# A change to a kernel

A Trainium2 kernel in raw Bass. Each change is traced through the code before it is run; then its result is given, and at the end why.

## The inputs

The reference program's inputs, by name, type and shape:

~~~text
L0_attn_x: float32 [2, 4096, 512]
L0_attn_wq: float32 [512, 512]
L0_attn_wk: float32 [512, 512]
L0_attn_wv: float32 [512, 512]
L0_attn_wo: float32 [512, 512]
L0_attn_wg1: float32 [512, 128]
L0_attn_wg2: float32 [128, 512]
L0_attn_norm_w: float32 [512]
L0_ffn_W_r: float32 [512, 512]
L0_ffn_W_k: float32 [512, 512]
L0_ffn_W_v: float32 [512, 512]
L0_ffn_mu_r: float32 [512]
L0_ffn_mu_k: float32 [512]
L0_c: float32 [2, 512]
L0_wmod: float32 [512, 3072]
~~~

## The kernel

This version passes the check below. Parts that the changes do not touch are left out, as marked.

~~~python
import concourse.bass as bass
from concourse import mybir
from contextlib import ExitStack
F32 = mybir.dt.float32
F32R = mybir.dt.float32r
I32 = mybir.dt.int32
ALU = mybir.AluOpType
ACT = mybir.ActivationFunctionType
P = 128
B, T, E = 2, 4096, 512
H = 4
KT = E // P
TB = 256
NC = TB // P
NB = B * T // TB
BPB = NB // B
G = H * NC
# ... lines 18 to 23 left out
XS = 4
def adaln_kernel(nc, x, wq, wk, wv, wo, wg1, wg2, norm_w, W_r, W_k, W_v, mu_r, mu_k, c, wmod, out):
    xf = x.rearrange("b t e -> (b t) e")
    of = out.rearrange("b t e -> (b t) e")
    x2d = nc.dram_tensor("x2_scratch", (B * T, E), F32, kind="Internal").ap()
    def sb(ctx, name, shape, dt=F32):
        return ctx.enter_context(nc.sbuf_tensor(name, shape, dt))
    def sem(ctx, name):
        return ctx.enter_context(nc.semaphore(name))
    def wait(eng, s, value):
        if not isinstance(value, int) or value > 0:
            eng.wait_ge(s, value)
    with ExitStack() as top:
        bank = [top.enter_context(nc.psum_tensor(f"bank{n}", [P, 512], F32)) for n in range(6)]
        lvl2 = top.enter_context(nc.psum_tensor("lvl2", [P, 1024], F32))
        lbank = [lvl2[:, 0:512], lvl2[:, 512:1024]]
        ident = sb(top, "ident", [P, P])
        flags = sb(top, "flags", [P, NB + 1])
        mhalf = sb(top, "mhalf", [P, NC])
        scl = [sb(top, f"scl{n}", [P, NB, KT]) for n in range(2)]
        sft = [sb(top, f"sft{n}", [P, NB, KT]) for n in range(2)]
        gab = sb(top, "gab", [P, 2 * B, E])
# ... lines 46 to 64 stand in the diff
        "stat": sem(ctx, f"{name}_stat"), "var": sem(ctx, f"{name}_var"), "ve_ready": sem(ctx, f"{name}_ve_ready"),
        "rstd": sem(ctx, f"{name}_rstd"), "xn_ready": sem(ctx, f"{name}_xn_ready"),
    }
def slot(n):
    return bass.ds(n % XS, 1)
# ... lines 70 to 73 left out
def ln_load(sp, ln, src, n, par):
    sp.dma_start(ln["xs"][:, slot(n), :].rearrange("p a (c e) -> p (a c) e", c=NC),
                 src[rows(n), :].rearrange("(c p) e -> p c e", p=P)).then_inc(ln["x_in"][par], 16)
def ln_stats(dve, ln, n, half, par):
    dve.wait_ge(ln["x_in"][par], 16 * (half + 1))
    for ch in range(NC):
        last = dve.bn_stats(ln["st"][:, ch, :], chunk(ln, n, ch))
    last.then_inc(ln["stat"], 1)
def ln_var(dve, ln, n):
    for ch in range(NC):
        last = dve.bn_aggr(ln["mv"][:, ch, :], ln["st"][:, ch, :])
    last.then_inc(ln["var"], 1)
    dve.wait_ge(ln["var"], n + 1)
    dve.tensor_scalar(ln["ve"][:, :], ln["mv"][:, :, 1], EPS, None, ALU.add).then_inc(ln["ve_ready"], 1)
def ln_rstd(pool, ln, mhalf, n):
    pool.wait_ge(ln["ve_ready"], n + 1)
    pool.tensor_tensor(out=ln["rs"][:, :], in0=ln["ve"][:, :], in1=mhalf[:, :], op=ALU.pow).then_inc(ln["rstd"], 1)
def ln_apply(dve, ln, n):
    dve.wait_ge(ln["rstd"], n + 1)
    for ch in range(NC):
        last = dve.tensor_scalar(ln["xn"][:, ch, :], chunk(ln, n, ch), ln["mv"][:, ch, 0:1], ln["rs"][:, ch:ch + 1],
                                 ALU.subtract, ALU.mult)
    last.then_inc(ln["xn_ready"], 1)
def setup(nc, sb, sem, wait, env):
    bank, lvl2, ident, flags, mhalf, masks = (env[n] for n in ("bank", "lvl2", "ident", "flags", "mhalf", "masks"))
    scl, sft, gab, W, ln = (env[n] for n in ("scl", "sft", "gab", "W", "ln1"))
# ... lines 100 to 106 stand in the diff
        raw = {n: sb(ctx, f"raw_{n}", [P, KT, E]) for n in "qkvo"}
        raw["g1"] = sb(ctx, "raw_g1", [P, KT, P])
        raw["g2"] = sb(ctx, "raw_g2", [P, 1, E])
        vrows = sb(ctx, "vrows", [(B + 3) * KT, P])
        cT, nw = env["vec"][:, 0:B * KT], env["vec"][:, B * KT:(B + 1) * KT]
        csig = sb(ctx, "csig", [P, B * KT])
# ... lines 113 to 115 left out
        sel = sb(ctx, "sel", [B, B, P])
        mrow = sb(ctx, "mrow", [B, 6, E])
        gmag = sb(ctx, "gmag", [B, 2, E])
# ... lines 119 to 121 left out
        small_in, vec_turned, vec_sb = (sem(ctx, n) for n in ("small_in", "vec_turned", "vec_sb"))
        mod_in = [sem(ctx, f"mod_in{n}") for n in range(6)]
        raw_in = {n: sem(ctx, f"raw_in_{n}") for n in ("q", "k", "v", "o", "g1", "g2")}
        sig_ready, silu_ready, mod_ready, row_sb, cols_ready, gate_rows, gates_spread = (
            sem(ctx, n) for n in ("sig_ready", "silu_ready", "mod_ready", "row_sb", "cols_ready", "gate_rows", "gates_spread"))
        const_set, step_pool = sem(ctx, "const_set"), sem(ctx, "step_pool")
# ... lines 128 to 148 stand in the diff
                act.activation(csig[:, :], cT, ACT.Sigmoid).then_inc(sig_ready, 1)
                def mod_row(n):
                    act.wait_ge(mod_ready, n + 1)
                    act.copy(mrow[:, ORDER[n], :], bank[n][0:B, :]).then_inc(row_sb, 1)
                def high(name):
                    if name == "o":
                        act.wait_ge(wo_centred, 1)
                    else:
                        act.wait_ge(raw_in[name], 16)
                    act.copy(W[name][0][:, :, :], raw[name][:, :, :]).then_inc(hi_done, 1)
                high("q")
                mod_row(0)
                mod_row(1)
                high("k")
# ... lines 163 to 177 stand in the diff
                pool.memset(maskf[:, :, :], 1.0).then_inc(step_pool, 1)
                pool.memset(flags[:, :], 1.0).then_inc(step_pool, 1)
                pool.memset(sel[:, :, :], 1.0).then_inc(step_pool, 1)
                pool.memset(mhalf[:, :], -0.5).then_inc(step_pool, 1)
                pool.memset(mean_m[:, :], 1.0 / E).then_inc(const_set, 1)
# ... lines 183 to 185 left out
                pool.affine_select(out=sel[:, :, :], in_=sel[:, :, :], compare_op=ALU.is_equal, fill=0.0,
                                   base=0, pattern=[[-1, B], [0, P]], channel_multiplier=1).then_inc(const_set, 1)
# ... lines 188 to 198 left out
            @block.vector
            def _(dve):
                dve.wait_ge(vec_turned, 1)
# ... lines 202 to 211 stand in the diff
                    dve.tensor_tensor(out=lo[:, :, :], in0=raw[name][:, :, :], in1=hi[:, :, :].bitcast(F32), op=ALU.subtract)
                def cols(n):
                    dve.wait_ge(cols_ready, n + 1)
                    half = mcol[:, 2 * n:2 * n + 2, :, :]
                    dve.tensor_copy(half.rearrange("p v k b -> p (v k b)"), lvl2[:, n * 2 * KT * B:(n + 1) * 2 * KT * B]).then_inc(mcopy, 1)
                    dve.wait_ge(mcopy, n + 1)
                    for b in range(B):
                        blocks = slice(b * BPB, (b + 1) * BPB)
                        dve.tensor_scalar(scl[n][:, blocks, :], mcol[:, 2 * n:2 * n + 1, :, b].to_broadcast([P, BPB, KT]),
                                          1.0, None, ALU.add)
                        dve.tensor_copy(sft[n][:, blocks, :], mcol[:, 2 * n + 1:2 * n + 2, :, b].to_broadcast([P, BPB, KT]))
                low("q", 1)
                dve.wait_ge(raw_in["o"], 16)
# ... lines 225 to 239 stand in the diff
                    last = dve.tensor_scalar(gsgn[:, n, :], mrow[:, v, :], 0.0, 2.0, ALU.is_ge, ALU.mult)
                last.then_inc(mag, 1)
                dve.wait_ge(mag, 1)
                dve.tensor_scalar(gmag[:, :, :], gmag[:, :, :], FLOOR, None, ALU.max).then_inc(mag, 1)
# ... lines 244 to 249 stand in the diff
            @block.tensor
            def _(pe):
                pe.wait_ge(const_set, 3)
                pe.wait_ge(small_in, 64)
                n = (B + 3) * KT
                pe.transpose(bank[5][:, 0:n], vrows[:, :], ident[0:n, 0:n]).then_inc(vec_turned, 1)
                pe.wait_ge(silu_ready, 1)
                def mod_rows(n):
                    v = ORDER[n]
                    pe.wait_ge(mod_in[v], 16)
                    for k in range(KT):
# ... lines 261 to 292 stand in the diff
        hF = sb(ctx, "hF", [P, KT, TB])
        hT = [sb(ctx, f"hT_{part}", [P, KT, TB], F32R) for part in ("hi", "lo")]
        Q = [sb(ctx, f"Q{n}", [P, G, P]) for n in range(2)]
        K = [sb(ctx, f"K{n}", [P, G, P]) for n in range(2)]
        f = sb(ctx, "f", [P, G, P])
        Qo = sb(ctx, "Qo", [P, G, P // 2])
        V = [sb(ctx, f"V{n}", [P, NC, E]) for n in range(2)]
        og = [sb(ctx, f"og{n}", [P, NC, E]) for n in range(2)]
        g1 = [sb(ctx, f"g1_{part}", [P, TB], F32R) for part in ("hi", "lo")]
        eq = sb(ctx, "eq", [P, E])
        Tot = sb(ctx, "Tot", [P, G * P])
        A = sb(ctx, "A", [P, G, P])
        Kt = sb(ctx, "Kt", [P, NC, H, P])
        S = [sb(ctx, f"S{n}", [P, H, P]) for n in range(NC)]
        ogT = [sb(ctx, f"ogT_{part}", [P, NC, KT, P], F32R) for part in ("hi", "lo")]
        y = sb(ctx, "y", [P, NC, E])
        sto = sb(ctx, "sto", [P, NC, 6])
# ... lines 310 to 316 stand in the diff
        h_hi, q_sb, qodd, f_eq, f_sb, level, merged, g1_lo, ogt_lo, s_mid, s_new, og_sb, sto_s, varo, ve_o, y_sb, s_flag = (
            sem(ctx, n) for n in ("h_hi", "q_sb", "qodd", "f_eq", "f_sb", "level", "merged", "g1_lo", "ogt_lo",
                                  "s_mid", "s_new", "og_sb", "sto_s", "varo", "ve_o", "y_sb", "s_flag"))
        rstdo, h_lo, x2_sb = (sem(ctx, n) for n in ("rstdo", "h_lo", "x2_sb"))
        def run(eng, start, body):
# ... lines 322 to 324 left out
            with eng.Fori(1, NB // 2 - 1) as half:
                body(half, 0, True, True, True)
                body(half, 1, True, True, True)
            body(NB // 2 - 1, 0, True, False, True)
            body(NB // 2 - 1, 1, False, False, True)
        def level_bank(idx):
            return bank[3][:, :] if idx == 1 else lbank[idx % 2]
# ... lines 332 to 338 stand in the diff
                def body(half, par, has_next, has_next2, has_prev):
                    n = 2 * half + par
                    if has_next2:
                        wait(sp, x_out[par], 16 * half)
# ... lines 343 to 353 stand in the diff
                    wait(pool, ticked, ticks)
                    pool.tensor_tensor(out=tick[:, :], in0=mhalf[:, 0:1], in1=mhalf[:, 0:1], op=ALU.mult).then_inc(ticked, 1)
                def rstd_o(n):
                    pool.wait_ge(ve_o, n + 1)
                    pool.tensor_tensor(out=rso[:, :], in0=veo[:, :], in1=mhalf[:, :], op=ALU.pow).then_inc(rstdo, 1)
                def h_low(n):
                    wait(pool, h_hi, n + 1)
                    pool.tensor_tensor(out=hT[1][:, :, :], in0=hF[:, :, :], in1=hT[0][:, :, :].bitcast(F32),
                                       op=ALU.subtract).then_inc(h_lo, 1)
                def add(n, ch):
                    wait(pool, y_sb, 2 * n + ch + 1)
                    carry(2 * n + ch)
                    dst = xs[:, slot(n), ch * E:(ch + 1) * E].rearrange("p a e -> p (a e)")
                    pool.tensor_tensor(out=dst, in0=dst, in1=y[:, ch, :], op=ALU.add).then_inc(x2_sb, 1)
# ... lines 368 to 371 left out
                def body(half, par, has_next, has_next2, has_prev):
# ... lines 373 to 375 left out
                    if has_next2:
                        ln_rstd(pool, ln, mhalf, n + 2)
                    if has_prev:
                        add(n - 1, 0)
                    if has_next2:
                        h_low(n + 2)
                    if has_prev:
# ... lines 383 to 388 stand in the diff
            def _(act):
                def h_affine(n):
                    wait(act, h_lo, n)
                    for k in range(KT):
                        if k % 2 == 0:
                            act.wait_ge(mm["t1"], 2 * n + k // 2 + 1)
                        src = bank[5 - 5 * (k // 2)][:, (k % 2) * TB:(k % 2 + 1) * TB]
# ... lines 396 to 406 left out
                def v_copy(n, par, ch):
                    act.wait_ge(mm["v"], 2 * n + ch + 1)
                    act.copy(V[par][:, ch, :], bank[ch][:, :]).then_inc(v_sb, 1)
                def g1_high(n):
                    act.wait_ge(mm["g1"], n + 1)
                    act.copy(g1[0][:, :], bank[2][:, 0:TB]).then_inc(g1_hi, 1)
                def gate(n, par, ch):
                    wait(act, sto_s, 2 * (n - 1))
                    act.wait_ge(mm["gate"], 2 * n + ch + 1)
                    act.activation(og[par][:, ch, :], bank[ch][:, :], ACT.Sigmoid).then_inc(gate_sb, 1)
                def start():
                    for n, src in enumerate((env["W_r"], env["W_k"])):
                        act.dma_start(ffn_raw[n][:, :, :], src.rearrange("(k p) n -> p k n", p=P)).then_inc(w_in, 16)
# ... lines 420 to 430 left out
                def body(half, par, has_next, has_next2, has_prev):
                    n = 2 * half + par
                    if has_prev:
                        for ch in range(NC):
                            act.wait_ge(mm["t2"], 2 * (n - 1) + ch + 1)
                            act.copy(ogT[0][:, ch, :, :].rearrange("p k t -> p (k t)"), bank[ch][:, :]).then_inc(ogt_hi, 1)
# ... lines 437 to 444 left out
                    src = level_bank(6).rearrange("p (g t) -> p g t", g=G)
# ... lines 446 to 452 left out
                    act.copy(A[0:64, :, 64:128], level_bank(7).rearrange("p (g t) -> p g t", g=G)[0:64, :, :]).then_inc(merged_act, 1)
                    if has_next:
                        g1_high(n + 1)
                    for ch in range(NC):
                        act.wait_ge(mm["kt"], 2 * n + ch + 1)
                        act.copy(Kt[:, ch, :, :].rearrange("p h t -> p (h t)"), bank[4 + ch][:, :]).then_inc(kt_sb, 1)
# ... lines 459 to 464 left out
                for ch in range(NC):
                    act.wait_ge(mm["t2"], 2 * (NB - 1) + ch + 1)
                    act.copy(ogT[0][:, ch, :, :].rearrange("p k t -> p (k t)"), bank[ch][:, :]).then_inc(ogt_hi, 1)
            @block.vector
            def _(dve):
# ... lines 470 to 472 left out
                def q_silu(n, par, pair):
                    dve.wait_ge(q_sig, 2 * n + pair + 1)
                    dst = Q[par][:, 4 * pair:4 * pair + 4, :].rearrange("p g t -> p (g t)")
                    dve.scalar_tensor_tensor(out=dst, in0=bank[2 + pair][:, :], scalar=QSCALE, in1=dst,
                                             op0=ALU.mult, op1=ALU.mult).then_inc(q_sb, 1)
                def f_signed(n, par, pair):
                    dve.wait_ge(k_f, 2 * n + pair + 1)
                    dst = f[:, 4 * pair:4 * pair + 4, :].rearrange("p g t -> p (g t)")
                    wait(dve, f_sb, 2 * n + pair)
                    dve.tensor_scalar(eq[:, :], dst, 0.5, 2.0, ALU.is_equal, ALU.mult).then_inc(f_eq, 1)
# ... lines 483 to 485 left out
                def q_odd(n, par):
                    dve.wait_ge(f_sb, 2 * (n + 1))
                    dve.wait_ge(q_sb, 2 * (n + 1))
                    dve.tensor_tensor(out=Qo[:, :, :], in0=Q[par][:, :, 1::2], in1=f[:, :, 1::2], op=ALU.mult).then_inc(qodd, 1)
# ... lines 490 to 537 left out
                def level_merge(n, m, idx):
                    nb = 64 // m
                    dst = A[:, :, :].rearrange("p g (n two m) -> p g n two m", two=2, m=m)[:, :, :, 1, :]
                    src = level_bank(idx).rearrange("p (g n m) -> p g n m", g=G, m=m)
                    msk = masks[:, idx - 1, :].rearrange("p (n m) -> p n m", m=m).unsqueeze(1).to_broadcast([P, G, nb, m])
                    dve.copy_predicated(dst, msk, src).then_inc(merged, 1)
# ... lines 544 to 549 left out
                def start():
                    dve.memset(S[0][:, :, :], 0.0)
                    ln_stats(dve, ln, 1, 0, 1)
                    dve.wait_ge(ln["stat"], 2)
                    ln_var(dve, ln, 1)
                    h_high(0)
                    dve.wait_ge(mm["t1"], 2)
# ... lines 557 to 564 left out
                def body(half, par, has_next, has_next2, has_prev):
# ... lines 566 to 571 left out
                    dve.tensor_tensor(out=A[:, :, :], in0=lvl2[:, :].rearrange("p (g t) -> p g t", g=G),
                                      in1=ident[:, :].unsqueeze(1).to_broadcast([P, G, P]), op=ALU.mult).then_inc(merged, 1)
# ... lines 574 to 592 left out
                    if has_next2:
                        dve.wait_ge(mm["t1"], 2 * (n + 2))
# ... lines 595 to 627 left out
                    if has_prev:
# ... lines 629 to 631 left out
                run(dve, start, body)
                dve.wait_ge(sto_s, 2 * NB)
# ... lines 634 to 639 stand in the diff
            def _(pe):
                def product(dst, lhs, rhs, steps):
                    terms = [(a, b, s) for s in range(steps) for a, b in ((0, 0), (0, 1), (1, 0))]
                    for t, (a, b, s) in enumerate(terms):
                        last = pe.matmul(dst, lhs(a, s), rhs(b, s), start=(t == 0), stop=(t == len(terms) - 1))
                    return last
                def t1(n):
                    pe.wait_ge(ln["xn_ready"], n + 1)
                    for k in range(KT):
# ... lines 649 to 651 left out
                        if k % 2:
                            last.then_inc(mm["t1"], 1)
# ... lines 654 to 659 left out
                def v_rows(ch):
                    product(bank[ch][:, :], lambda a, s: hT[a][:, s, ch * P:(ch + 1) * P],
                            lambda b, s: W["v"][b][:, s, :], KT).then_inc(mm["v"], 1)
                def g1_rows():
                    product(bank[2][:, 0:TB], lambda a, s: W["g1"][a][:, s, :], lambda b, s: hT[b][:, s, :], KT).then_inc(mm["g1"], 1)
                def gate_rows(ch):
                    product(bank[ch][:, :], lambda a, s: g1[a][:, ch * P:(ch + 1) * P],
                            lambda b, s: W["g2"][b][:, s, :], 1).then_inc(mm["gate"], 1)
# ... lines 668 to 672 left out
                def wo_rows(n, ch):
                    pe.wait_ge(ogt_lo, 2 * n + ch + 1)
                    product(bank[3 - 2 * ch][:, :], lambda a, s: ogT[a][:, ch, s, :],
                            lambda b, s: W["o"][b][:, s, :], KT).then_inc(mm["wo"], 1)
# ... lines 677 to 695 left out
                def body(half, par, has_next, has_next2, has_prev):
                    n = 2 * half + par
                    q, k = Q[par], K[par]
                    def level_product(idx):
# ... lines 700 to 703 left out
                        else:
                            pe.wait_ge(level, NU * n + idx - 1)
# ... lines 706 to 717 stand in the diff
                                                     k[:, g, 64 * b:64 * b + 32], q[:, g, 64 * b + 32:64 * b + 64], start=True, stop=True)
                            else:
                                last = pe.matmul(dst[0:64, g * 64:(g + 1) * 64], k[:, g, 0:64], q[:, g, 64:128], start=True, stop=True)
# ... lines 721 to 814 left out
                pe.wait_ge(y_sb, 2 * (NB - 1))
                for ch in range(NC):
                    t2(NB - 1, (NB - 1) % 2, ch)
                for ch in range(NC):
                    pe.wait_ge(s_mid, NB)
                    if ch == 1:
                        pe.wait_ge(ogt_lo, 2 * NB)
                    wo_rows(NB - 1, ch)
def ffn(nc, sb, sem, wait, env):
    ident, flags, mhalf = (env[n] for n in ("ident", "flags", "mhalf"))
    gab, scl, sft, x2d, of = (env[n] for n in ("gab", "scl", "sft", "x2d", "of"))
    bank8 = env["bank"] + env["lbank"]
    ffn_raw, w_in = env["ffn_raw"], env["w_in"]
    mur, muk = (env["vec"][:, (B + n) * KT:(B + n + 1) * KT] for n in (1, 2))
# ... lines 829 to 837 stand in the diff
        dd = sb(ctx, "dd", [P, KT, TB])
        xk32 = sb(ctx, "xk32", [P, KT, TB])
        xr32 = sb(ctx, "xr32", [P, KT, TB])
        xk = [sb(ctx, f"xk_{part}", [P, KT, TB], F32R) for part in ("hi", "lo")]
        xr = [sb(ctx, f"xr_{part}", [P, KT, TB], F32R) for part in ("hi", "lo")]
        rl = sb(ctx, "rl", [P, KT, TB])
        ka = [sb(ctx, f"ka_{part}", [P, KT, TB], F32R) for part in ("hi", "lo")]
        r = sb(ctx, "r", [P, NC, E])
        x_out = [sem(ctx, f"fx_out{n}") for n in range(2)]
        wt, wt_hi, wt_lo = sem(ctx, "wt"), sem(ctx, "wt_hi"), sem(ctx, "wt_lo")
        mm = {n: sem(ctx, f"fmm_{n}") for n in ("t", "k", "r", "v")}
        relu, ka_hi, h_sb, r_sig, xk_hi, xr_hi = (sem(ctx, n) for n in ("relu", "ka_hi", "h_sb", "r_sig", "xk_hi", "xr_hi"))
        halo, diff, xk_f, xr_f, xk_lo, xr_lo, sq, ka_lo, rv = (
            sem(ctx, n) for n in ("halo", "diff", "xk_f", "xr_f", "xk_lo", "xr_lo", "sq", "ka_lo", "rv"))
        r_gb, x3 = (sem(ctx, n) for n in ("r_gb", "x3"))
        def run(eng, start, body):
# ... lines 854 to 860 left out
            body(NB // 2 - 1, 1, False, False, True)
        with nc.Block() as block:
            @block.sync
            def _(sp):
                def store(n, par):
                    wait(sp, x3, 2 * (n + 1))
# ... lines 867 to 874 stand in the diff
                        wait(sp, x_out[par], 16 * half)
                        sp.wait_ge(ln["stat"], n + 1)
                        ln_load(sp, ln, x2d, n + 2, par)
                    if has_prev:
                        store(n - 1, 1 - par)
                run(sp, start, body)
                store(NB - 1, (NB - 1) % 2)
                for q in range(2):
                    sp.wait_ge(x_out[q], 16 * (NB // 2))
            @block.gpsimd
            def _(pool):
                def carry(ticks):
# ... lines 887 to 893 stand in the diff
                    if has_next2:
                        ln_rstd(pool, ln, mhalf, n + 2)
# ... lines 896 to 907 left out
            def _(act):
                def h_affine(n):
                    wait(act, halo, n + 1)
                    for k in range(KT):
                        if k % 2 == 0:
                            act.wait_ge(mm["t"], 2 * n + k // 2 + 1)
# ... lines 914 to 933 stand in the diff
                        act.wait_ge(mm["k"], 2 * n + pair + 1)
# ... lines 935 to 952 stand in the diff
                def shift(n):
                    dve.wait_ge(h_sb, n + 1)
                    prev = h2[:, :, 0:TB]
                    dve.tensor_tensor(out=dd[:, :, :], in0=h2[:, :, 1:TB + 1], in1=prev, op=ALU.subtract).then_inc(diff, 1)
                    dve.wait_ge(diff, n + 1)
                    for dst, mu, s in ((xk32, muk, xk_f), (xr32, mur, xr_f)):
                        for k in range(KT):
                            last = dve.scalar_tensor_tensor(out=dst[:, k, :], in0=dd[:, k, :], scalar=mu[:, k:k + 1],
                                                            in1=h2[:, k, 0:TB], op0=ALU.mult, op1=ALU.add)
                        last.then_inc(s, 1)
# ... lines 963 to 986 stand in the diff
                    dve.wait_ge(mm["t"], 2)
                    ln_apply(dve, ln, 1)
                def body(half, par, has_next, has_next2, has_prev):
                    n = 2 * half + par
                    for pair in range(2):
# ... lines 992 to 1002 stand in the diff
                        if has_next2:
                            dve.wait_ge(ln["stat"], n + 3)
# ... lines 1005 to 1011 stand in the diff
                    for ch in range(NC):
                        dve.wait_ge(mm["v"], 2 * n + ch + 1)
# ... lines 1014 to 1017 left out
            def _(pe):
# ... lines 1019 to 1023 left out
                def transposes(n):
                    pe.wait_ge(ln["xn_ready"], n + 1)
                    wait(pe, h_sb, n)
                    for k in range(KT):
                        for ch in range(NC):
                            col = (k % 2) * TB + ch * P
# ... lines 1030 to 1045 stand in the diff
                    for d in range(KT):
                        if d % 2 == 0:
                            wait(pe, relu, 2 * (n - 1) + d // 2 + 1)
                        last = product(KK[d // 2][:, (d % 2) * TB:(d % 2 + 1) * TB],
# ... lines 1050 to 1063 stand in the diff
                                lambda b, s: W["v"][b][:, s, :], KT).then_inc(mm["v"], 1)
                run(pe, start, body)
_INS = ['L0_attn_x', 'L0_attn_wq', 'L0_attn_wk', 'L0_attn_wv', 'L0_attn_wo', 'L0_attn_wg1', 'L0_attn_wg2', 'L0_attn_norm_w',
# ... lines 1067 to 1082 left out
~~~

## The check

Each version is built for the chip and then run in the instruction-level simulator with its race detector on. The run must end, and the outputs must be finite and agree with the reference within bounds. A version can fail by a data race, a semaphore race, a deadlock, NaN or inf, wrong values, a read of memory that it has not written, or a refusal by the build. The simulator fills memory that was never written with NaN and refuses most reads of bytes that still belong to an earlier tile. The race detector takes semaphore waits and drains, with what follows from them, as order. Queue order serves between TensorE's matmuls and transposes, except in the row-tile case below; on another engine it does not order a compute instruction's write after an earlier compute instruction's read, whatever the distance. It also counts as data races, when nothing orders them, two engines on one PSUM bank and 32-partition quadrant, reads included; two matmuls from different row tiles of one tiling mode into one bank and quadrant; and two Pool instructions in which different Q7 cores both read or both write the same 16 partitions, the cores being counted from each operand's start partition. A wait on an engine's compute instruction covers its earlier compute instructions. Most reads of SBUF or PSUM bytes last written under another tensor's name are refused, padding included.

## Change 1, to the kernel above

~~~diff
--- before.py
+++ after.py
@@ -46,19 +46,22 @@
         vec = sb(top, "vec", [P, (B + 3) * KT])
         ffn_raw = [sb(top, f"ffn_raw{n}", [P, KT, E]) for n in range(2)]
         w_in = sem(top, "w_in")
+        x2_out = [sem(top, f"x2_out{n}") for n in range(2)]
+        xs = sb(top, "xs", [P, XS, NC * E])
+        xn = sb(top, "xn", [P, NC, E])
+        ln1, ln2 = (ln_state(top, sb, sem, f"ln{n}", xs, xn) for n in (1, 2))
         attn = ExitStack()
         W = {}
         for name, kt, n in (("q", KT, E), ("k", KT, E), ("v", KT, E), ("o", KT, E), ("g1", KT, P), ("g2", 1, E)):
             W[name] = [sb(attn, f"w{name}_{part}", [P, kt, n], F32R) for part in ("hi", "lo")]
         masks = sb(attn, "masks", [P, 5, 64], I32)
-        ln1 = ln_state(attn, sb, sem, "ln1")
         setup(nc, sb, sem, wait, locals())
         attend(nc, sb, sem, wait, locals())
         attn.close()
         ffn(nc, sb, sem, wait, locals())
-def ln_state(ctx, sb, sem, name):
+def ln_state(ctx, sb, sem, name, xs, xn):
     return {
-        "xs": sb(ctx, f"{name}_xs", [P, XS, NC * E]), "xn": sb(ctx, f"{name}_xn", [P, NC, E]),
+        "xs": xs, "xn": xn,
         "st": sb(ctx, f"{name}_st", [P, NC, 6]), "mv": sb(ctx, f"{name}_mv", [P, NC, 2]),
         "ve": sb(ctx, f"{name}_ve", [P, NC]), "rs": sb(ctx, f"{name}_rs", [P, NC]),
         "x_in": [sem(ctx, f"{name}_x_in{n}") for n in range(2)],
@@ -100,7 +103,7 @@
     wmod, c = env["wmod"], env["c"]
     GATES = (2, 5)
     COLS = (1, 0, 4, 3)
-    ORDER = (1, 0, 2, 4, 3, 5)
+    ORDER = (1, 0, 2, 5, 4, 3)
     with ExitStack() as ctx:
         mod_raw = [sb(ctx, f"mod_raw{n}", [P, KT, E]) for n in range(3)] + env["ffn_raw"]
         mod_raw.append(mod_raw[0])
@@ -128,21 +131,25 @@
         mcopy, mag, hi_done, wo_scaled, mean_ready, mean_copied, wo_centred = (
             sem(ctx, n) for n in ("mcopy", "mag", "hi_done", "wo_scaled", "mean_ready", "mean_copied", "wo_centred"))
         order = ["q", "k", "o", "v", "g1", "g2"]
+        def vector_load(eng, n, src):
+            eng.dma_start(vrows[(B + n) * KT:(B + n + 1) * KT, :], src.rearrange("(k p) -> k p", p=P)).then_inc(small_in, 16)
         with nc.Block() as block:
             @block.sync
             def _(sp):
                 sp.dma_start(vrows[0:B * KT, :], c.rearrange("b (k p) -> (b k) p", p=P)).then_inc(small_in, 16)
-                for n, src in enumerate((env["norm_w"], env["mu_r"], env["mu_k"])):
-                    sp.dma_start(vrows[(B + n) * KT:(B + n + 1) * KT, :], src.rearrange("(k p) -> k p", p=P)).then_inc(small_in, 16)
-                ln_load(sp, ln, env["xf"], 0, 0)
+                vector_load(sp, 1, env["mu_r"])
                 for n, v in enumerate(ORDER):
                     if n == 5:
                         sp.wait_ge(mod_ready, 1)
                     sp.dma_start(mod_raw[n][:, :, :], wmod[:, v * E:(v + 1) * E].rearrange("(k p) n -> p k n", p=P)
                                  ).then_inc(mod_in[v], 16)
+                    if n == 1:
+                        ln_load(sp, ln, env["xf"], 0, 0)
                 ln_load(sp, ln, env["xf"], 1, 1)
             @block.scalar
             def _(act):
+                vector_load(act, 0, env["norm_w"])
+                vector_load(act, 2, env["mu_k"])
                 for n in order:
                     act.dma_start(raw[n][:, :, :], env["w" + n].rearrange("(k p) n -> p k n", p=P)).then_inc(raw_in[n], 16)
                 act.wait_ge(vec_sb, 1)
@@ -163,15 +170,20 @@
                 act.wait_ge(mean_ready, 1)
                 act.copy(mean_sb[:, 0, :], lvl2[:, 512:1024]).then_inc(mean_copied, 1)
                 mod_row(2)
+                mod_row(3)
                 high("v")
                 high("g1")
                 high("g2")
-                for n in range(3, 6):
-                    mod_row(n)
+                mod_row(4)
                 high("o")
-                for n in range(2 * B):
+                def spread(n):
                     act.wait_ge(gates_spread, n + 1)
                     act.copy(gab[:, n, :], bank[n][:, :])
+                spread(0)
+                spread(1)
+                mod_row(5)
+                spread(2)
+                spread(3)
             @block.gpsimd
             def _(pool):
                 pool.memset(ident[:, :], 0.0).then_inc(step_pool, 1)
@@ -202,10 +214,6 @@
                 dve.tensor_copy(env["vec"][:, :], bank[5][:, 0:(B + 3) * KT]).then_inc(vec_sb, 1)
                 dve.wait_ge(sig_ready, 1)
                 dve.tensor_tensor(out=csil[:, :, :].rearrange("p b k -> p (b k)"), in0=cT, in1=csig[:, :], op=ALU.mult).then_inc(silu_ready, 1)
-                ln_stats(dve, ln, 0, 0, 0)
-                dve.wait_ge(ln["stat"], 1)
-                ln_var(dve, ln, 0)
-                ln_apply(dve, ln, 0)
                 def low(name, n):
                     dve.wait_ge(hi_done, n)
                     hi, lo = W[name]
@@ -225,15 +233,16 @@
                 for k in range(KT):
                     last = dve.tensor_scalar(raw["o"][:, k, :], raw["o"][:, k, :], nw[:, k:k + 1], None, ALU.mult)
                 last.then_inc(wo_scaled, 1)
+                cols(0)
+                ln_stats(dve, ln, 0, 0, 0)
+                dve.wait_ge(ln["stat"], 1)
+                ln_var(dve, ln, 0)
                 low("k", 2)
-                cols(0)
+                ln_apply(dve, ln, 0)
                 dve.wait_ge(mean_copied, 1)
                 dve.tensor_tensor(out=raw["o"][:, :, :], in0=raw["o"][:, :, :],
                                   in1=mean_sb[:, :, :].to_broadcast([P, KT, E]), op=ALU.subtract).then_inc(wo_centred, 1)
-                for n, name in enumerate(("v", "g1", "g2"), 3):
-                    low(name, n)
-                low("o", 6)
-                dve.wait_ge(row_sb, 6)
+                dve.wait_ge(row_sb, 4)
                 for n, v in enumerate(GATES):
                     dve.scalar_tensor_tensor(out=gmag[:, n, :], in0=mrow[:, v, :], scalar=-1.0, in1=mrow[:, v, :],
                                              op0=ALU.mult, op1=ALU.max)
@@ -244,6 +253,8 @@
                 dve.wait_ge(mag, 2)
                 dve.scalar_tensor_tensor(out=gmag[:, :, :], in0=gsgn[:, :, :], scalar=-1.0, in1=gmag[:, :, :],
                                          op0=ALU.add, op1=ALU.mult).then_inc(gate_rows, 1)
+                for n, name in enumerate(("v", "g1", "g2", "o"), 3):
+                    low(name, n)
                 cols(1)
                 dve.wait_ge(step_pool, 5 + 2 * 5)
                 dve.tensor_copy(masks[:, :, :], maskf[:, :, :])
@@ -261,32 +272,36 @@
                         last = pe.matmul(bank[n][0:B, :], csil[:, :, k], mod_raw[n][:, k, :], start=(k == 0), stop=(k == KT - 1))
                     last.then_inc(mod_ready, 1)
                 def mod_cols(n):
-                    pe.wait_ge(row_sb, 2 if n == 0 else 5)
+                    pe.wait_ge(row_sb, 2 if n == 0 else 6)
                     wait(pe, mcopy, n)
                     for q in range(2):
                         for t in range(KT):
                             col = ((2 * n + q) * KT + t) * B
                             last = pe.transpose(lvl2[:, col:col + B], mrow[:, COLS[2 * n + q], t * P:(t + 1) * P], ident[0:B, 0:B])
                     last.then_inc(cols_ready, 1)
+                def spread(n):
+                    pe.wait_ge(row_sb, 4)
+                    for b in range(B):
+                        pe.matmul(bank[n * B + b][:, :], sel[:, b, :], gmag[:, n, :], start=True, stop=True).then_inc(gates_spread, 1)
                 mod_rows(0)
                 mod_rows(1)
+                mod_cols(0)
                 pe.wait_ge(wo_scaled, 1)
                 for k in range(KT):
                     last = pe.matmul(lvl2[:, 512:1024], mean_m[:, :], raw["o"][:, k, :], start=(k == 0), stop=(k == KT - 1))
                 last.then_inc(mean_ready, 1)
-                mod_cols(0)
-                for n in range(2, 6):
+                for n in range(2, 5):
                     mod_rows(n)
+                pe.wait_ge(gate_rows, 1)
+                spread(0)
+                mod_rows(5)
+                spread(1)
                 mod_cols(1)
-                pe.wait_ge(gate_rows, 1)
-                for n in range(2):
-                    for b in range(B):
-                        pe.matmul(bank[n * B + b][:, :], sel[:, b, :], gmag[:, n, :], start=True, stop=True).then_inc(gates_spread, 1)
 def attend(nc, sb, sem, wait, env):
     bank, lvl2, lbank, ident, flags, mhalf, masks = (env[n] for n in ("bank", "lvl2", "lbank", "ident", "flags", "mhalf", "masks"))
     W, gab, scl, sft, xf, x2d = (env[n] for n in ("W", "gab", "scl", "sft", "xf", "x2d"))
     ffn_raw, w_in, ln = env["ffn_raw"], env["w_in"], env["ln1"]
-    xs, xn = ln["xs"], ln["xn"]
+    ln2, x_out, xs, xn = (env[n] for n in ("ln2", "x2_out", "xs", "xn"))
     with ExitStack() as ctx:
         tick = sb(ctx, "tick", [P, 1])
         ticked = sem(ctx, "ticked")
@@ -310,7 +325,6 @@
         mvo = sb(ctx, "mvo", [P, NC, 2])
         veo = sb(ctx, "veo", [P, NC])
         rso = sb(ctx, "rso", [P, NC])
-        x_out = [sem(ctx, f"x_out{n}") for n in range(2)]
         mm = {n: sem(ctx, f"mm_{n}") for n in ("t1", "q", "k", "v", "g1", "gate", "lvl", "kt", "o", "ds", "t2", "wo")}
         h_full, q_sig, k_f, v_sb, g1_hi, gate_sb, kt_sb, ogt_hi, merged_act = (
             sem(ctx, n) for n in ("h_full", "q_sig", "k_f", "v_sb", "g1_hi", "gate_sb", "kt_sb", "ogt_hi", "merged_act"))
@@ -332,7 +346,7 @@
         with nc.Block() as block:
             @block.sync
             def _(sp):
-                def store(n, half, par):
+                def store(n, par):
                     wait(sp, x2_sb, 2 * (n + 1))
                     sp.dma_start(x2d[rows(n), :].rearrange("(c p) e -> p c e", p=P),
                                  xs[:, slot(n), :].rearrange("p a (c e) -> p (a c) e", c=NC)).then_inc(x_out[par], 16)
@@ -343,11 +357,12 @@
                         sp.wait_ge(ln["stat"], n + 1)
                         ln_load(sp, ln, xf, n + 2, par)
                     if has_prev:
-                        store(n - 1, None, 1 - par)
+                        store(n - 1, 1 - par)
                 run(sp, lambda: None, body)
-                store(NB - 1, None, (NB - 1) % 2)
-                for q in range(2):
-                    sp.wait_ge(x_out[q], 16 * (NB // 2))
+                for n in range(2):
+                    sp.wait_ge(x_out[n], 16 * (NB // 2 - 1))
+                    ln_load(sp, ln2, x2d, n, n)
+                store(NB - 1, (NB - 1) % 2)
             @block.gpsimd
             def _(pool):
                 def carry(ticks):
@@ -383,6 +398,7 @@
                         add(n - 1, 1)
                 run(pool, start, body)
                 rstd_o(NB - 1)
+                ln_rstd(pool, ln2, mhalf, 0)
                 add(NB - 1, 0)
                 add(NB - 1, 1)
             @block.scalar
@@ -634,6 +650,11 @@
                 gated_var(NB - 1)
                 for ch in range(NC):
                     ogt_low(NB - 1, ch)
+                ln_stats(dve, ln2, 0, 0, 0)
+                dve.wait_ge(ln2["stat"], 1)
+                ln_var(dve, ln2, 0)
+                dve.wait_ge(mm["t1"], 2 * NB)
+                ln_apply(dve, ln2, 0)
                 for ch in range(NC):
                     wo_scale(NB - 1, ch, B - 1)
             @block.tensor
@@ -706,12 +727,16 @@
                             pe.wait_ge(merged, 6 * n + min(max(1, idx - 1), 6))
                         dst = level_bank(idx)
                         for g in range(G):
-                            if m == 1:
-                                last = pe.matmul(dst[:, g * 64:(g + 1) * 64], k[:, g, :], Qo[:, g, :], start=True, stop=True)
-                            elif m <= 16:
-                                rhs = q[:, g, :].rearrange("p (n two m) -> p n two m", two=2, m=m)[:, :, 1, :]
-                                last = pe.matmul(dst[:, g * 64:(g + 1) * 64].rearrange("p (n m) -> p n m", m=m),
-                                                 k[:, g, :], rhs, start=True, stop=True)
+                            if m <= 16:
+                                for b in range(2):
+                                    part = dst[64 * b:64 * b + 64, g * 64 + 32 * b:g * 64 + 32 * b + 32]
+                                    tokens = slice(64 * b, 64 * b + 64)
+                                    if m == 1:
+                                        last = pe.matmul(part, k[:, g, tokens], Qo[:, g, 32 * b:32 * b + 32], start=True, stop=True)
+                                    else:
+                                        rhs = q[:, g, tokens].rearrange("p (n two m) -> p n two m", two=2, m=m)[:, :, 1, :]
+                                        last = pe.matmul(part.rearrange("p (n m) -> p n m", m=m), k[:, g, tokens], rhs,
+                                                         start=True, stop=True)
                             elif m == 32:
                                 for b in range(2):
                                     last = pe.matmul(dst[64 * b:64 * b + 32, g * 64 + 32 * b:g * 64 + 32 * b + 32],
@@ -829,9 +854,11 @@
     KK, TT, RR, FV = bank8[0:2], bank8[2:4], bank8[4:6], bank8[6:8]
     with ExitStack() as ctx:
         W = {n: [sb(ctx, f"f{n}_{part}", [P, KT, E], F32R) for part in ("hi", "lo")] for n in "rkv"}
-        ffn_raw = ffn_raw + [sb(ctx, "ffn_raw2", [P, KT, E])]
-        ln = ln_state(ctx, sb, sem, "ln2")
-        xs, xn = ln["xs"], ln["xn"]
+        raw = {"r": ffn_raw[0], "k": ffn_raw[1], "v": sb(ctx, "v_raw", [P, KT, E])}
+        v_in = sem(ctx, "v_in")
+        TURNS = [(name, u) for name in "krv" for u in range(KT)]
+        TURN_BANK = [bank8[n] for n in (0, 1, 6, 7, 4, 5, 6, 7, 6, 7, 6, 7)]
+        ln, x2_out, xs, xn = (env[n] for n in ("ln2", "x2_out", "xs", "xn"))
         tick = sb(ctx, "ftick", [P, 1])
         ticked = sem(ctx, "fticked")
         h2 = sb(ctx, "h2", [P, KT, TB + 1])
@@ -867,8 +894,8 @@
                     sp.dma_start(of[rows(n), :].rearrange("(c p) e -> p c e", p=P),
                                  xs[:, slot(n), :].rearrange("p a (c e) -> p (a c) e", c=NC)).then_inc(x_out[par], 16)
                 def start():
-                    for n in range(2):
-                        ln_load(sp, ln, x2d, n, n)
+                    for q in range(2):
+                        sp.wait_ge(x2_out[q], 16 * (NB // 2))
                 def body(half, par, has_next, has_next2, has_prev):
                     n = 2 * half + par
                     if has_next2:
@@ -887,7 +914,6 @@
                     wait(pool, ticked, ticks)
                     pool.tensor_tensor(out=tick[:, :], in0=mhalf[:, 0:1], in1=mhalf[:, 0:1], op=ALU.mult).then_inc(ticked, 1)
                 def start():
-                    ln_rstd(pool, ln, mhalf, 0)
                     ln_rstd(pool, ln, mhalf, 1)
                 def body(half, par, has_next, has_next2, has_prev):
                     n = 2 * half + par
@@ -914,20 +940,24 @@
                         last = act.activation(h2[:, k, 1:TB + 1], TT[k // 2][:, (k % 2) * TB:(k % 2 + 1) * TB], ACT.Identity,
                                               scale=scl[1][:, bass.ds(n, 1), k], bias=sft[1][:, bass.ds(n, 1), k])
                     last.then_inc(h_sb, 1)
-                def highs(n):
-                    act.wait_ge(xk_f, n + 1)
-                    wait(act, mm["k"], 2 * n)
-                    act.copy(xk[0][:, :, :], xk32[:, :, :]).then_inc(xk_hi, 1)
-                    act.wait_ge(xr_f, n + 1)
-                    wait(act, mm["r"], 2 * n)
-                    act.copy(xr[0][:, :, :], xr32[:, :, :]).then_inc(xr_hi, 1)
+                def high(n, name):
+                    ready, used, part, full, done = ((xk_f, "k", xk, xk32, xk_hi) if name == "k" else
+                                                     (xr_f, "r", xr, xr32, xr_hi))
+                    act.wait_ge(ready, n + 1)
+                    wait(act, mm[used], 2 * n)
+                    act.copy(part[0][:, :, :], full[:, :, :]).then_inc(done, 1)
+                def weights_high(turns):
+                    for t in turns:
+                        name, u = TURNS[t]
+                        act.wait_ge(wt, t + 1)
+                        act.copy(W[name][0][:, u, :], TURN_BANK[t][:, :]).then_inc(wt_hi, 1)
                 def start():
-                    act.dma_start(ffn_raw[2][:, :, :], env["W_v"].rearrange("(k p) n -> p k n", p=P)).then_inc(w_in, 16)
-                    for u in range(3 * KT):
-                        act.wait_ge(wt, u + 1)
-                        act.copy(W["rkv"[u // KT]][0][:, u % KT, :], bank8[u % 8][:, :]).then_inc(wt_hi, 1)
+                    act.dma_start(raw["v"][:, :, :], env["W_v"].rearrange("(k p) n -> p k n", p=P)).then_inc(v_in, 16)
                     h_affine(0)
-                    highs(0)
+                    weights_high(range(0, 4))
+                    high(0, "k")
+                    weights_high(range(4, 8))
+                    high(0, "r")
                 def body(half, par, has_next, has_next2, has_prev):
                     n = 2 * half + par
                     for pair in range(2):
@@ -935,18 +965,23 @@
                         wait(act, ka_lo, 2 * n)
                         act.activation(rl[:, 2 * pair:2 * pair + 2, :].rearrange("p k t -> p (k t)"), KK[pair][:, :],
                                        ACT.Relu).then_inc(relu, 1)
+                    if not has_prev:
+                        weights_high(range(8, 10))
                     for pair in range(2):
                         act.wait_ge(sq, 2 * n + pair + 1)
                         wait(act, mm["v"], 2 * n)
                         act.copy(ka[0][:, 2 * pair:2 * pair + 2, :], rl[:, 2 * pair:2 * pair + 2, :]).then_inc(ka_hi, 1)
                     if has_next:
                         h_affine(n + 1)
+                    if not has_prev:
+                        weights_high(range(10, 12))
                     for ch in range(NC):
                         act.wait_ge(mm["r"], 2 * n + ch + 1)
                         wait(act, x3, 2 * n)
                         act.activation(r[:, ch, :], RR[ch][:, :], ACT.Sigmoid).then_inc(r_sig, 1)
                     if has_next:
-                        highs(n + 1)
+                        high(n + 1, "k")
+                        high(n + 1, "r")
                 run(act, start, body)
             @block.vector
             def _(dve):
@@ -963,24 +998,25 @@
                     dve.wait_ge(xr_f, n + 1)
                     dve.tensor_scalar(h2[:, :, 0:1], h2[:, :, TB:TB + 1], flags[:, bass.ds(n + 1, 1)], None,
                                       ALU.mult).then_inc(halo, 1)
-                def lows(n):
-                    for part, full, hi_s, lo_s in ((xk, xk32, xk_hi, xk_lo), (xr, xr32, xr_hi, xr_lo)):
-                        dve.wait_ge(hi_s, n + 1)
-                        dve.tensor_tensor(out=part[1][:, :, :], in0=full[:, :, :], in1=part[0][:, :, :].bitcast(F32),
-                                          op=ALU.subtract).then_inc(lo_s, 1)
+                def low(n, name):
+                    part, full, hi_s, lo_s = (xk, xk32, xk_hi, xk_lo) if name == "k" else (xr, xr32, xr_hi, xr_lo)
+                    dve.wait_ge(hi_s, n + 1)
+                    dve.tensor_tensor(out=part[1][:, :, :], in0=full[:, :, :], in1=part[0][:, :, :].bitcast(F32),
+                                      op=ALU.subtract).then_inc(lo_s, 1)
+                def weights_low(turns):
+                    for t in turns:
+                        name, u = TURNS[t]
+                        hi, lo = W[name]
+                        dve.wait_ge(wt_hi, t + 1)
+                        dve.tensor_tensor(out=lo[:, u, :], in0=TURN_BANK[t][:, :], in1=hi[:, u, :].bitcast(F32),
+                                          op=ALU.subtract).then_inc(wt_lo, 1)
                 def start():
                     dve.memset(h2[:, :, 0:1], 0.0).then_inc(halo, 1)
-                    ln_stats(dve, ln, 0, 0, 0)
-                    dve.wait_ge(ln["stat"], 1)
-                    ln_var(dve, ln, 0)
-                    ln_apply(dve, ln, 0)
-                    for u in range(3 * KT):
-                        dve.wait_ge(wt_hi, u + 1)
-                        w = W["rkv"[u // KT]]
-                        dve.tensor_tensor(out=w[1][:, u % KT, :], in0=bank8[u % 8][:, :], in1=w[0][:, u % KT, :].bitcast(F32),
-                                          op=ALU.subtract).then_inc(wt_lo, 1)
                     shift(0)
-                    lows(0)
+                    weights_low(range(0, 4))
+                    low(0, "k")
+                    weights_low(range(4, 8))
+                    low(0, "r")
                     ln_stats(dve, ln, 1, 0, 1)
                     dve.wait_ge(ln["stat"], 2)
                     ln_var(dve, ln, 1)
@@ -992,11 +1028,15 @@
                         part = rl[:, 2 * pair:2 * pair + 2, :]
                         dve.wait_ge(relu, 2 * n + pair + 1)
                         dve.tensor_tensor(out=part, in0=part, in1=part, op=ALU.mult).then_inc(sq, 1)
+                    if not has_prev:
+                        weights_low(range(8, 10))
                     for pair in range(2):
                         part = rl[:, 2 * pair:2 * pair + 2, :]
                         dve.wait_ge(ka_hi, 2 * n + pair + 1)
                         dve.tensor_tensor(out=ka[1][:, 2 * pair:2 * pair + 2, :], in0=part,
                                           in1=ka[0][:, 2 * pair:2 * pair + 2, :].bitcast(F32), op=ALU.subtract).then_inc(ka_lo, 1)
+                    if not has_prev:
+                        weights_low(range(10, 12))
                     if has_next2:
                         ln_stats(dve, ln, n + 2, half + 1, par)
                     if has_next:
@@ -1005,7 +1045,8 @@
                         shift(n + 1)
                         if has_next2:
                             ln_var(dve, ln, n + 2)
-                        lows(n + 1)
+                        low(n + 1, "k")
+                        low(n + 1, "r")
                     if has_next2:
                         dve.wait_ge(mm["t"], 2 * (n + 2))
                         ln_apply(dve, ln, n + 2)
@@ -1030,16 +1071,19 @@
                             last = pe.transpose(TT[k // 2][:, col:col + P], xn[:, ch, k * P:(k + 1) * P], ident[:, :])
                         if k % 2:
                             last.then_inc(mm["t"], 1)
+                def turn(turns):
+                    for t in turns:
+                        name, u = TURNS[t]
+                        if t >= 6:
+                            pe.wait_ge(wt_lo, {6: 3, 7: 4, 8: 7, 9: 8, 10: 9, 11: 10}[t])
+                        for d in range(KT):
+                            last = pe.transpose(TURN_BANK[t][:, d * P:(d + 1) * P], raw[name][:, d, u * P:(u + 1) * P], ident[:, :])
+                        last.then_inc(wt, 1)
                 def start():
-                    pe.wait_ge(w_in, 48)
-                    for u in range(3 * KT):
-                        wait(pe, wt_lo, u - 7)
-                        for d in range(KT):
-                            last = pe.transpose(bank8[u % 8][:, d * P:(d + 1) * P],
-                                                ffn_raw[u // KT][:, d, (u % KT) * P:(u % KT + 1) * P], ident[:, :])
-                        last.then_inc(wt, 1)
-                    pe.wait_ge(wt_lo, 3 * KT)
                     transposes(0)
+                    pe.wait_ge(w_in, 32)
+                    turn(range(0, 8))
+                    pe.wait_ge(wt_lo, 4)
                 def body(half, par, has_next, has_next2, has_prev):
                     n = 2 * half + par
                     pe.wait_ge(xk_lo, n + 1)
@@ -1050,14 +1094,21 @@
                                        lambda a, s: W["k"][a][:, s, d * P:(d + 1) * P], lambda b, s: xk[b][:, s, :], KT)
                         if d % 2:
                             last.then_inc(mm["k"], 1)
+                    if not has_prev:
+                        pe.wait_ge(v_in, 16)
+                        turn(range(8, 10))
                     if has_next:
                         transposes(n + 1)
+                    if not has_prev:
+                        turn(range(10, 12))
                     pe.wait_ge(xr_lo, n + 1)
                     for ch in range(NC):
                         wait(pe, r_sig, 2 * (n - 1) + ch + 1)
                         product(RR[ch][:, :], lambda a, s: xr[a][:, s, ch * P:(ch + 1) * P],
                                 lambda b, s: W["r"][b][:, s, :], KT).then_inc(mm["r"], 1)
                     pe.wait_ge(ka_lo, 2 * (n + 1))
+                    if not has_prev:
+                        pe.wait_ge(wt_lo, 3 * KT)
                     for ch in range(NC):
                         wait(pe, rv, 2 * (n - 1) + ch + 1)
                         product(FV[ch][:, :], lambda a, s: ka[a][:, s, ch * P:(ch + 1) * P],
~~~

### Trace

1. Hunks in order.
 - Top: `x2_out`, `xs`, `xn`, `ln1` and `ln2` move to the top stack. `ln_state` takes `xs, xn`.
 - Setup: `ORDER` becomes (1,0,2,5,4,3). Two vector loads go to the Activation queue, and `ln_load` 0 is issued after matrix 1.
 - Setup ACT, DVE and PE: `mod_row`, `high`, `spread`, `cols(0)`, `ln_*` and `low` are reordered over banks 0 to 5 and `lvl2`.
 - Attend: `x_out` is now `x2_out`. The SP tail preloads ln2 blocks 0 and 1, Pool gets `ln_rstd(ln2, 0)`, and DVE gets ln2 statistics and apply.
 - Levels m<=16: each product is split into two 64-partition blocks.
 - FFN: `TURNS` and `TURN_BANK` drive the weight turns, `v_in` is added, `highs`/`lows` are split, and `x2_out` is waited at start.

2. Space. Top is about 47.8 KB: gab 8192, ffn_raw 16384, xs 16384, xn 4096, and small tensors. Attention weights and masks are 75008 bytes. The printed attend tensors, hF through y, sum to 83968. The total with attend's tensors is about 206.8 KB against about 212,800 bytes. Growth over the passing code is only ln2's 48+16+8+8 = 80 bytes, so room is not a concern.

3. Small loads. `vector_load` increments `small_in` three times and `c` once. PE waits 64, which is every increment, so the two queues cause no ambiguity.

4. Setup rows. n=0,1 give rows 1,0 and `mod_cols(0)` waits `row_sb` 2. GATES 2,5 are n=2,3 and DVE waits 4. `mod_cols(1)` needs rows 4,3, which are n=4,5, and it waits 6. `mod_raw[5]` is `mod_raw[0]`, reloaded after `mod_ready` 1. Each count matches its rows.

5. Can setup deadlock?
 - PE: rows 0,1, cols(0), mean, rows 2,3,4, then `gate_rows`.
 - ACT reaches `mod_row(2)` and `mod_row(3)` after `mean_ready`, so `row_sb` 4 is met. DVE then gives `gate_rows` before the lows.
 - ACT `mod_row(4)` needs only PE rows 4. `high("o")` gives `hi_done` 6, which `low("o", 6)` wants.
 - ACT spread(0), spread(1) follow PE's first spread. `mod_row(5)` follows, PE has issued `mod_rows(5)`, and `cols(1)` comes last.
 No cycle appears.

6. Setup PSUM. Spread(0) writes banks 0,1 and spread(1) writes banks 2,3, after `row_sb` 4, so ACT's reads of n=0..3 are done. `mod_rows(5)` writes bank 5, whose `vec` copy came before `silu_ready`. `mod_cols(0)` uses lvl2's first bank and the mean its second. `mod_cols(1)` waits `mcopy` 1. The bank accesses are ordered.

7. Level products. For b=1, `k[:, g, 64:128]` goes to partitions 64..127, columns g*64+32..g*64+63. `Qo` columns 32..63 are the odd tokens of 64..127. For m=2 the view is n=16, m=2, giving 32 columns. Contraction stays at 128 rows, so no distinct row tiles arise. Off-diagonal blocks are now stale. `level_merge` reads them but uses only masked places, and bank 3 and `lvl2` were fully written under the same names (the q product, and the idx 0 product read whole by the `A` multiply). The mask construction is left out; levels with m=32 and m=64 supply the cross-block entries. Every matmul has `start=True`, and nothing accumulates, so cleared bits do no harm.

8. SP tail in attention. The body waits `wait(sp, x_out[par], 16 * half)` before loading n+2. At n=4, half=2, stores 0 and 2 are the only even stores issued: two increments of 16, wait 32, exact. At n=28 it waits 224, which is stores 0..26, again exact. At n=29 the wait is on parity 1, then `store(28)` is issued. Bodies 30 and 31 have `has_next2` False, so no `x_out` wait is executed; they issue store(29) and store(30). Store 30 needs only `x2_sb` 62, which Pool's adds give and which says nothing of DMA 28.

9. The tail then executes `sp.wait_ge(x_out[n], 16 * (NB // 2 - 1))`, which is 240. For n=0, even stores 0,2,...,28 are 15 and store 30 is a sixteenth, already issued. Does anything observe store 28 before store 30 starts? The last wait on `x_out[0]` was 224 in body 28. None of the later printed waits on SP reads it. Both DMAs are in flight on one semaphore, and 240 can be reached by 28's increments, by 30's, or by a mixture. The Trainium skill's DMA page says completion is not FIFO per issuing engine and that two DMAs sharing a semaphore can fill each other's count. The following `ln_load(sp, ln2, x2d, 0, 0)` overwrites slot 0, the very slot (28 % 4 = 0) store 28 reads. So the wait does not identify store 28.

10. For n=1, odd stores 1..29 number 15 and store 31 is issued later. Wait 240 is exact, and slot 1 held block 29. FFN start waits 256 on both, also exact, before slots 2 and 3 are refilled.

11. Attention tail progress. SP needs store 29 and 30, Pool's body supplies both. DVE ln2 statistics then feed Pool's `ln_rstd` before `add(31)`. DVE waits `mm["t1"]` 64 before overwriting `xn`, and 2 x 32 increments exist. `rstd_o(31)` precedes on Pool and `gated_var` precedes on DVE. No hang there.

12. FFN turns. Turn 6 (bank 6) waits `wt_lo` 3, covering turn 2; 7 waits 4; 8 waits 7; 9 waits 8; 10 waits 9; 11 waits 10. All match the previous user of the bank. KK banks 0,1 follow `wt_lo` 4. RR banks 4,5 follow 8, by turn 9. FV banks 6,7 follow 12. W_r is complete at 8 and W_v at 12. `w_in` 32 is exact, and `v_in` covers `v_raw`.

13. FFN progress in block 0. PE turn 10 needs `wt_lo` 9, which DVE gives after `sq`. ACT does `h_affine(1)` after PE's `transposes(1)`, then highs 10,11. DVE lows 10,11 precede `shift(1)`. That chain moves forward.

14. Weighing: the single finding is the wait of 240 on `x2_out[0]` with store 28 and store 30 both outstanding. It follows from program order in every schedule. It also leaves the overwrite of slot 0 without a wait that shows store 28 complete, but the first thing at fault is the wait met by different increments. The forecast is a semaphore race, with a data race on `xs` second. The reservation is whether the detector counts DMAs of one queue as ordered.

Verdict before the run: it fails with a semaphore race (chance of passing: 17 in 100).

### Result

The version failed with a semaphore race.

~~~text
SemaphoreRace: SP (I-388) waits for semaphore $101 x2_out0 >= 240, which can be met by SP (I-380) (incremented it to 240) and also by SP (I-386) (incremented it to 256): on hardware the wait may pass after either.
~~~

## Trying a fix

Step 9 found it: I-388 is the tail wait for 240 on `x2_out0`, I-380 likely store 28, and I-386 store 30, reaching 256. Parity 0 must wait for all sixteen stores; parity 1 stays at 240, because store 31 is issued later.

~~~diff
--- before.py
+++ after.py
@@ -361,5 +361,5 @@
                 run(sp, lambda: None, body)
                 for n in range(2):
-                    sp.wait_ge(x_out[n], 16 * (NB // 2 - 1))
+                    sp.wait_ge(x_out[n], 16 * (NB // 2 - n))
                     ln_load(sp, ln2, x2d, n, n)
                 store(NB - 1, (NB - 1) % 2)
~~~

The waits become 256 and 240, each the sum of every store issued so far on its semaphore, so slot 0 is refilled only after stores 28 and 30 land. Store 30 needs only Pool's adds for block 30, which precede `ln_rstd(pool, ln2, mhalf, 0)`, so no cycle arises. No space changes. The remaining risk is a second fault in the reordered setup or weight turns, where the printed counts agree. Chance of passing: 83 in 100.

The patched version passed the check.

The pass confirms the counts 256 and 240, and no second fault showed, though the patched version was not run on a chip. The try's claim that no cycle arises also needs DVE to supply `y_sb` for block 30 before its own tail, which stands in left-out lines; that the run ended bears it out. The patch cures the fault with more order than slot 0 needs: the first ln2 load now also waits for store 30, and the second load is issued behind it, so their overlap with that store is given up. The reordered setup and weight turns passed only together, so no hunk of them is proven alone.

## Why change 1 failed

An increment that a wait for at least a count on a DMA semaphore did not count is safe only where it is ordered after the wait or after the increments that the wait counted; store 30's is ordered neither after the wait nor after store 28's. Before the change the full 256 followed every store, and the loads came in `ffn`. On a chip (not run) the load could overwrite slot 0 while store 28 reads it only where their packets for the same bytes run on different engines; one ring keeps that order, and these two DMAs have like shapes over the same 128 partitions.

The trace in hindsight. The forecast was right, and by the real cause; steps 8 and 9 decided it. Step 10's contrast also recounts: odd stores 1 to 29 make 240 exactly, with store 31 issued later. The message settles step 14's reservation: the completions of DMAs issued from one queue are not taken as ordered. The second fault named there, a data race on `xs`, was not reported, and the patched version passed. Step 7 rested partly on left-out mask construction and product lines; the patched version's pass supports its result in the simulator. One clause of it is wrong: the m=32 products stay inside the 64-token blocks, and of the two levels it names only m=64 supplies entries across them.

To carry over. For a wait for at least a count on a DMA semaphore, count every DMA on that semaphore that may already be issued at the wait; one that the count leaves out is safe only where it is ordered after the DMAs that were counted, and otherwise it can fill the count in their place.
